# A change to a kernel

A Trainium2 kernel in raw Bass. Each change is traced through the code before it is run; then its result is given, and at the end why.

## The inputs

From the reference program:

~~~python
kernel_name = 'mk_adj_preln_d1_adj_256_ce24c2'
_drawn_inputs = setup_inputs
def setup_inputs(seed: int = 0):
    np.random.seed(seed)
    _w = jnp.asarray
    def _rec_inputs():
        import jax
        import jax.numpy as jnp
        _gk = jax.random.key(seed)
        x = -0.000929 + 1 * jax.random.normal(jax.random.fold_in(_gk, 1), (8192, 256), jnp.float32)
        _a = jax.random.bernoulli(jax.random.fold_in(_gk, 2), 0.000488281, (8192, 8192))
        adj = _a.astype(jnp.int32)
        return x, adj
    x, adj = _rec_inputs()
    def _L0_gnn_setup():
        import jax, jax.numpy as jnp
        import numpy as np
        N, IN_F, H, D = (4096, 256, 4, 64)
        NEG_SLOPE = 0.2
        key = jax.random.key(seed)
        ks = jax.random.split(key, 8)
        s_w = 1.0 / np.sqrt(H * D)
        s_u = 1.0
        return {'inputs': jax.random.normal(ks[0], (N, IN_F), jnp.float32), 'adj_mat': jax.random.randint(ks[1], (N, N), 0, 2, jnp.int32), 'weight': jax.random.normal(ks[2], (IN_F, H * D), jnp.float32) * s_w, 'weight_u': jax.random.normal(ks[3], (H, D, 1), jnp.float32) * s_u, 'weight_v': jax.random.normal(ks[4], (H, D, 1), jnp.float32) * s_u, 'bias': jax.random.normal(ks[5], (1, H * D), jnp.float32) * s_w, 'proj_w': jax.random.normal(ks[6], (H * D, IN_F), jnp.float32) * (1.0 / np.sqrt(IN_F)), 'proj_b': jax.random.normal(ks[7], (H * D,), jnp.float32) * (1.0 / np.sqrt(IN_F))}
    _L0_gnn_all = _L0_gnn_setup()
    _L0_gnn_in = {k: v for k, v in _L0_gnn_all.items() if k in ('weight', 'weight_u', 'weight_v', 'bias', 'proj_w', 'proj_b', )}
    del _L0_gnn_all
    return {
        "x": x,
        "adj": adj,
        "L0_gnn_weight": _L0_gnn_in["weight"],
        "L0_gnn_weight_u": _L0_gnn_in["weight_u"],
        "L0_gnn_weight_v": _L0_gnn_in["weight_v"],
        "L0_gnn_bias": _L0_gnn_in["bias"],
        "L0_gnn_proj_w": _L0_gnn_in["proj_w"],
        "L0_gnn_proj_b": _L0_gnn_in["proj_b"],
    }
def setup_inputs(seed=0):
    import zlib
    import numpy as np
    out = dict(_drawn_inputs(seed))
    spreads = {}
    factors = {}
    for name, (base, spread) in spreads.items():
        noise = np.random.default_rng([zlib.crc32(name.encode()), seed]).standard_normal(out[name].shape)
        drawn = base * np.exp(spread * noise) if base else spread * noise
        out[name] = jnp.asarray(drawn.astype(out[name].dtype))
    for name, factor in factors.items():
        out[name] = (out[name] * factor).astype(out[name].dtype)
    return out
~~~

## The kernel

This version passes the check below. Parts that the changes do not touch are left out, as marked.

~~~python
from contextlib import ExitStack
import concourse.bass as bass
from concourse import mybir
ALU = mybir.AluOpType
ACT = mybir.ActivationFunctionType
F32 = mybir.dt.float32
BF16 = mybir.dt.bfloat16
I32 = mybir.dt.int32
U32 = mybir.dt.uint32
AX_X = mybir.AxisListType.X
P = 128
SLOTS = 16
OWN = 5
SPILL = SLOTS - OWN
BLOCKS = OWN + 1
BITS = 8
LOAD = 4
UNITS = 4
HELD = 6
GS = 2
ALONE = 4
RING = 3
FIRST = 16
LAST = 16383
NEG = -1e30
SLOPE = 0.2
EPS = 1e-5
class Steps:
    def __init__(self, sem):
        self.sem, self.n = sem, 0
    def __call__(self, ins):
        ins.then_inc(self.sem, 1)
        self.n += 1
        return self.n
def gat_kernel(nc, x, adj, weight, weight_u, weight_v, bias, proj_wT, proj_b, out):
    N, D = x.shape
    H, HD = weight_u.shape[0], weight_u.shape[1]
    HF = H * HD
    KC = D // P
    TILES = N // P
    WORDS = N // BITS
    ROWS_STEP = P // BITS
    UT = BITS // UNITS
    BANKS = WORDS // 512
    CANDS = 64
    SEG = WORDS // (CANDS // 8)
    ROW = HF + H
    LOADS = TILES // LOAD
    assert 2 * N - 1 == LAST and LOADS == FIRST
    groups = [(t, GS) for t in range(0, TILES - ALONE, GS)] + [(t, 1) for t in range(TILES - ALONE, TILES)]
    G = len(groups)
    counts = [2, 1] * (G // 2 - 2) + [1] * (ALONE - 1)
    counts += [0] * (G + 2 - len(counts))
    assert sum(counts) == TILES - FIRST
    picks = [list(range(FIRST + sum(counts[:g]), FIRST + sum(counts[:g + 1]))) for g in range(G + 2)]
    for g in range(1, G):
        assert FIRST + sum(counts[:g]) >= groups[g][0] + groups[g][1]
    gathers = [sum(BLOCKS * groups[q][1] for q in range(g % RING, g + 1, RING)) for g in range(G)]
    R_OFF, R_ROW, R_F2, R_F1 = SLOTS, SLOTS + 1, SLOTS + 2, SLOTS + 2 + H
    REC = R_F1 + H
    SENT = R_F1 - OWN
    E_OFF, E_ROW, E_F2 = R_OFF - OWN, R_ROW - OWN, R_F2 - OWN
    with ExitStack() as ctx:
        def sb(name, shape, dt=F32):
            return ctx.enter_context(nc.sbuf_tensor(name, shape, dt))
        def ps(name, shape):
            return ctx.enter_context(nc.psum_tensor(name, shape, F32))
        def sem(name):
            return ctx.enter_context(nc.semaphore(name))
        table = nc.dram_tensor("support_table", (N, ROW), F32, kind="Internal").ap()
        adj_raw = sb("adj_raw", [P, HELD, UT, WORDS], I32)
        base = sb("base", [P, TILES, HF])
        record = sb("record", [P, TILES, REC])
        seg_top = sb("seg_top", [P, CANDS // 8])
        spilled = sb("spilled", [P, TILES], BF16)
        out_tile = sb("out_tile", [P, 4, HF])
        WIDE = RING * GS * BLOCKS * ROW
        att = sb("att", [P, WIDE])
        gathered = att[:, :].rearrange("p (r b k c) -> p r b k c", r=RING, b=GS, k=BLOCKS)
        XN = 2 * LOAD * D
        x_in = att[:, 0:XN].rearrange("p (b i d) -> p b i d", b=2, i=LOAD)
        xhat = att[:, XN:2 * XN].rearrange("p (b i d) -> p b i d", b=2, i=LOAD)
        SN = 2 * 2 * LOAD * ROW
        stage = att[:, 2 * XN:2 * XN + SN].rearrange("p (b h i c) -> p b h i c", b=2, h=2, i=LOAD)
        assert 2 * XN + SN <= WIDE
        uv_tmp = out_tile[:].rearrange("p (q c) d -> p q c d", q=2)
        ident = sb("ident", [P, P])
        ones_f = sb("ones_f", [P, 1])
        ones_b = sb("ones_b", [P, 1], BF16)
        before = sb("before", [P, P], BF16)
        minus_mid = sb("minus_mid", [P, P], BF16)
        w_all = sb("w_all", [P, KC, 2, ROW])
        uv_row = sb("uv_row", [P, 2, HF])
        bias_row = sb("bias_row", [P, HF])
        projb_row = sb("projb_row", [P, HF])
        eps_col = sb("eps_col", [P, 1])
        pack_w = sb("pack_w", [P, BITS, P], BF16)
        pack_i = sb("pack_i", [P, 1], I32)
        pack_blk = sb("pack_blk", [P, ROWS_STEP])
        ones_row = sb("ones_row", [2, P], BF16)
        place = sb("place", [2, WORDS], BF16)
        place_hi = sb("place_hi", [2, WORDS], BF16)
        bit_mask = sb("bit_mask", [P, BITS], I32)
        bit_code = sb("bit_code", [P, BITS], I32)
        bit_ramp = sb("bit_ramp", [P, BITS], I32)
        bit_one = sb("bit_one", [P, BITS], I32)
        edge_odd = sb("edge_odd", [P, P])
        edge_at = sb("edge_at", [P, 1])
        slot_no = sb("slot_no", [P, SPILL])
        row_no = sb("row_no", [P, P])
        hT = sb("hT", [P, 2, KC * P])
        stats = sb("stats", [P, LOAD, 6])
        mean_var = sb("mean_var", [P, LOAD, 2])
        std = sb("std", [P, LOAD])
        rstd = sb("rstd", [P, LOAD])
        cand = sb("cand", [P, CANDS])
        cand_rest = sb("cand_rest", [P, CANDS])
        words = sb("words", [P, 2, SLOTS])
        words_i = sb("words_i", [P, 2 * SLOTS], I32)
        marks = sb("marks", [P, 2 * SLOTS, BITS], I32)
        codes_i = sb("codes_i", [P, 2 * SLOTS, BITS], I32)
        codes = sb("codes", [P, 2, SLOTS * BITS])
        codes_rest = sb("codes_rest", [P, SLOTS * BITS])
        held = sb("held", [P, GS, SPILL])
        slot_pen = sb("slot_pen", [P, RING, GS, SPILL])
        mid = sb("mid", [P, GS])
        reach = sb("reach", [P, GS])
        distance = sb("distance", [P, GS, P])
        onehot = sb("onehot", [P, 2, GS, P])
        onehotT = sb("onehotT", [P, 2, GS, P])
        edge_rec = sb("edge_rec", [P, 2, GS, SENT])
        edge_slot = sb("edge_slot", [P, GS])
        slot_hot = sb("slot_hot", [P, 2, GS, SPILL])
        slot_nbr = sb("slot_nbr", [P, GS, SPILL])
        edge_nbr = sb("edge_nbr", [P, GS])
        idx = sb("idx", [P, RING, GS, BLOCKS], U32)
        score = sb("score", [P, GS, BLOCKS, H])
        void = sb("void", [P, GS, BLOCKS, H])
        score_slot = sb("score_slot", [P, GS, SPILL, H])
        row_score = sb("row_score", [P, GS, SLOTS, H])
        row_max = sb("row_max", [P, GS, H])
        row_ref = sb("row_ref", [P, GS, H])
        shifted = sb("shifted", [P, GS, BLOCKS, H])
        denom = sb("denom", [P, GS, H])
        rdenom = sb("rdenom", [P, GS, H])
        missed = sb("missed", [P, 4])
        verdict = sb("verdict", [1, 4])
        flag = sb("flag", [1, 1], I32)
        ps_words0 = ps("ps_words0", [P, WORDS])
# ... lines 150 to 159 left out
        def buffer_of(t):
            return 0 if t <= FIRST else (t - FIRST) % 2
# ... lines 162 to 176 left out
        s_rows_out = [sem(f"table_rows_out{b}") for b in range(2)]
        s_adj_in = [sem(f"adj_in{b}") for b in range(HELD)]
        s_adj_used = sem("adj_used")
        s_words_seen = sem("words_seen")
# ... lines 181 to 211 left out
        d_f1 = sem("dense_f1_spread")
        d_chain = [sem("dense_max_chain"), sem("dense_sum_chain")]
        d_shift = sem("dense_shifted")
        d_exp = sem("dense_exp")
        d_expT = sem("dense_exp_transposed")
        d_expT_sb = sem("dense_exp_transposed_in_sbuf")
        d_sup_in = sem("dense_support_in")
        d_part = sem("dense_partial_product")
        d_acc = sem("dense_accumulated")
        d_tail = sem("dense_tail_chain")
        d_out = sem("dense_out_ready")
        d_stored = sem("dense_out_stored")
        adj_low = adj_raw[:].rearrange("p u s e -> p (u s e)").bitcast(mybir.dt.float8e4).rearrange(
            "p (u s e o) -> p u s e o", u=HELD, s=UT, o=4)[:, :, :, :, 0]
        dn_adj = adj_raw[:, 0:UNITS].rearrange("p u s e -> p (u s e)")
        dn_adjf = att[:, 0:P]
        dn_diag, dn_s, dn_zero, dn_e, dn_eT = (
            att[:, P + q * H * P:P + (q + 1) * H * P].rearrange("p (h m) -> p h m", h=H) for q in range(5))
        dn_rest = att[:, P + 5 * H * P:]
        dn_acc = dn_rest[:, 0:HF]
        dn_sup = dn_rest[:, HF:2 * HF]
        dn_max, dn_part, dn_ref, dn_den, dn_rden = (
            dn_rest[:, 2 * HF + q * H:2 * HF + (q + 1) * H] for q in range(5))
        dn_ones = dn_rest[:, 3 * HF:3 * HF + P]
        ps_f1 = ps_words0[:, 0:H * P].rearrange("p (h m) -> p h m", h=H)
        ps_eT = ps_words0[:, 512:512 + H * P].rearrange("p (h m) -> p h m", h=H)
        adj_v = adj.rearrange("(T u s n) (m e) -> T u (n m) s e", u=UNITS, s=UT, n=ROWS_STEP, m=BITS)
        x_v = x.rearrange("(g i p) d -> g p i d", i=LOAD, p=P)
        table_v = table.rearrange("(g i p) d -> g p i d", i=LOAD, p=P)
        out_v = out.rearrange("(t p) d -> t p d", p=P)
        adj_rows = adj.rearrange("(t p) m -> t p m", p=P)
        table_rows = table[:, 0:HF].rearrange("(t p) d -> t p d", p=P)
        POOL_CONSTS = 22
        W_LOADS = 2 * KC + 4
        block = ctx.enter_context(nc.Block())
        @block.sync
        def _(sp):
            def load_x(g):
                if g >= 2:
                    sp.wait_ge(s_xhat, LOAD * (g - 1))
                    sp.wait_ge(s_basev, LOAD * (g - 1))
                sp.dma_start(x_in[:, g % 2], x_v[g]).then_inc(s_x_in[g % 2], 16)
            def load_adj(t):
                for u in range(UNITS):
                    n = UNITS * t + u
                    if n >= HELD:
                        sp.wait_ge(s_adj_used, n - HELD + 1)
                    sp.dma_start(adj_raw[:, n % HELD], adj_v[t, u]).then_inc(s_adj_in[n % HELD], 16)
            load_x(0)
            for dst, src in ((uv_row[:, 0, :], weight_u.rearrange("h d o -> o (h d)")),
                             (uv_row[:, 1, :], weight_v.rearrange("h d o -> o (h d)")),
                             (bias_row[:, :], bias),
                             (projb_row[:, :], proj_b.rearrange("(o d) -> o d", o=1))):
                sp.dma_start(dst, src.to_broadcast([P, HF])).then_inc(s_w_in, 16)
            for c in range(KC):
                sp.dma_start(w_all[:, c, 0, 0:HF], proj_wT[c * P:(c + 1) * P, :]).then_inc(s_w_in, 16)
                sp.dma_start(w_all[:, c, 1, 0:HF], weight[c * P:(c + 1) * P, :]).then_inc(s_w_in, 16)
            load_adj(0)
            load_x(1)
            load_adj(1)
            for g in range(2, LOADS):
                load_adj(g)
                load_x(g)
            for t in range(LOADS, TILES):
                load_adj(t)
            for b in range(4):
                sp.wait_ge(s_stored[b], 16 * (TILES // 4))
            sp.wait_ge(s_flag, 1)
            with sp.If(sp.value_load(flag[0:1, 0:1], min_val=0, max_val=1) > 0):
                with sp.Fori(0, TILES) as i:
                    sp.wait_ge(d_init, i + 1)
                    sp.dma_start(dn_adj, adj_rows[i]).then_inc(d_adj_in, 16)
                    with sp.Fori(0, TILES) as c:
                        sp.wait_ge(d_acc, TILES * i + c + i + 1)
                        sp.dma_start(dn_sup, table_rows[c]).then_inc(d_sup_in, 16)
                    sp.wait_ge(d_out, i + 1)
                    sp.dma_start(out_v[i], out_tile[:, 0, :]).then_inc(d_stored, 16)
                sp.wait_ge(d_stored, 16 * TILES)
        @block.tensor
        def _(pe):
            def transposes(t):
                pe.wait_ge(s_xhat, t + 1)
                if t >= 2:
                    pe.wait_ge(s_hT, t - 1)
                for c in range(KC):
                    mm = nc.tensor.transpose(ps_t[t % 2][:, c * P:(c + 1) * P],
                                             xhat[:, t // LOAD % 2, t % LOAD, c * P:(c + 1) * P], ident[:])
                mm.then_inc(s_xT, 1)
            def project(t):
                pe.wait_ge(s_hT, t + 1)
                if t >= 2:
                    pe.wait_ge(s_staged, t - 1)
                for half in range(2):
                    for c in range(KC):
                        mm = nc.tensor.matmul(ps_proj[t % 2][:, half, 0:ROW], hT[:, t % 2, c * P:(c + 1) * P],
                                              w_all[:, c, half, :], start=(c == 0), stop=(c == KC - 1))
                mm.then_inc(s_proj, 1)
            def pack_places(t):
                if buffer_of(t) == 1 and t == FIRST + 1:
                    pe.wait_ge(s_staged, TILES)
                elif t > 0:
                    pe.wait_ge(s_words_seen, t if t <= FIRST else t - 1)
                for k in range(BANKS):
                    nc.tensor.matmul(ps_words[buffer_of(t)][:, k * 512:(k + 1) * 512], ones_row[:],
                                     place[:, k * 512:(k + 1) * 512], start=True, stop=False)
            def pack_unit(t, u):
                n = UNITS * t + u
                pe.wait_ge(s_adj_in[n % HELD], 16 * (n // HELD + 1))
                for s in range(UT):
                    for k in range(BANKS):
                        mm = nc.tensor.matmul(ps_words[buffer_of(t)][:, k * 512:(k + 1) * 512],
                                              pack_w[:, u * UT + s, :], adj_low[:, n % HELD, s, k * 512:(k + 1) * 512],
                                              start=False, stop=(u == UNITS - 1 and s == UT - 1))
                mm.then_inc(s_adj_used, 1)
            pe.wait_ge(s_pool_const, POOL_CONSTS)
            pe.wait_ge(s_dve_const, 10)
            pack_places(0)
            for u in range(UNITS):
                pack_unit(0, u)
            pe.wait_ge(s_w_in, 16 * W_LOADS)
            pe.wait_ge(s_uv, 2 * KC)
            for g in range(LOADS):
                for q in range(LOAD + 1):
                    if q < LOAD:
                        transposes(LOAD * g + q)
                    if q > 0:
                        project(LOAD * g + q - 1)
                    if q == 1:
                        pack_places(g + 1)
                    if q > 0:
                        pack_unit(g + 1, q - 1)
            def offsets(g):
                first, size = groups[g]
                pe.wait_ge(s_spilled, g + 1)
                if g > 0:
                    pe.wait_ge(s_rec_sb, g)
                nc.tensor.matmul(ps_list[:, 0:size], before[:], spilled[:, first:first + size], start=True, stop=True)
                nc.tensor.matmul(ps_list[:, GS:GS + size], minus_mid[:], spilled[:, first:first + size],
                                 start=True, stop=True).then_inc(s_offset, 1)
            def edge_records(g):
                first, size = groups[g]
                pe.wait_ge(s_onehot, g + 1)
                pe.wait_ge(s_filed, g + 1)
                for b in range(size):
                    mm = nc.tensor.matmul(ps_rec[:, b], onehot[:, g % 2, b], record[:, first + b, OWN:R_F1],
                                          start=True, stop=True)
                mm.then_inc(s_rec, 1)
            def row_scores(g):
                pe.wait_ge(s_score, g + 1)
                for b in range(groups[g][1]):
                    mm = nc.tensor.matmul(ps_row[:, b].rearrange("p k h -> p (k h)"), onehotT[:, g % 2, b],
                                          score_slot[:, b].rearrange("p k h -> p (k h)"), start=True, stop=True)
                mm.then_inc(s_row, 1)
            def edge_refs(g):
                pe.wait_ge(s_ref, g + 1)
                for b in range(groups[g][1]):
                    mm = nc.tensor.matmul(ps_ref[:, b], onehot[:, g % 2, b], row_ref[:, b], start=True, stop=True)
                mm.then_inc(s_refe, 1)
            def aggregate(g):
                first, size = groups[g]
                if g > 0:
                    pe.wait_ge(s_out, first)
                for b in range(size):
                    pe.wait_ge(s_weighted, first + b + 1)
                    for k in range(BLOCKS):
                        mm = nc.tensor.matmul(ps_agg[:, b, 0:ROW], ident[:] if k < OWN else onehotT[:, g % 2, b],
                                              gathered[:, g % RING, b, k], start=(k == 0), stop=(k == BLOCKS - 1))
                    mm.then_inc(s_agg, 1)
            pe.wait_ge(s_staged, TILES)
            offsets(0)
            for g in range(G + 1):
                new = [t + 1 for t in picks[g] if t + 1 < TILES]
                for t in new[0:1]:
                    pack_places(t)
                    for u in range(UNITS // 2):
                        pack_unit(t, u)
                if g < G:
                    edge_records(g)
                if g > 0:
                    row_scores(g - 1)
                for t in new[0:1]:
                    for u in range(UNITS // 2, UNITS):
                        pack_unit(t, u)
                if g > 0:
                    edge_refs(g - 1)
                for t in new[1:]:
                    pack_places(t)
                    for u in range(UNITS):
                        pack_unit(t, u)
                if g + 1 < G:
                    offsets(g + 1)
                if g > 0:
                    aggregate(g - 1)
                if g == G:
                    pe.wait_ge(s_check, 1)
                    nc.tensor.matmul(ps_list[0:1, 0:1], missed[:, 2:3], ones_f[:], start=True, stop=True)
                    nc.tensor.matmul(ps_list[0:1, 64:64 + TILES], ones_b[:], spilled[:], start=True,
                                     stop=True).then_inc(s_missed, 1)
            pe.wait_ge(s_flag, 1)
            with pe.If(pe.value_load(flag[0:1, 0:1], min_val=0, max_val=1) > 0):
                def spread_f1(n):
                    pe.wait_ge(d_diag, n + 1)
                    nc.tensor.matmul(ps_f1, dn_ones, dn_diag, start=True, stop=True).then_inc(d_f1, 1)
                with pe.Fori(0, TILES) as i:
                    with pe.Fori(0, TILES) as c:
                        spread_f1(2 * TILES * i + c)
                    with pe.Fori(0, TILES) as c:
                        spread_f1(2 * TILES * i + TILES + c)
                        pe.wait_ge(d_exp, TILES * i + c + 1)
                        for h in range(H):
                            mm = nc.tensor.transpose(ps_eT[:, h, :], dn_e[:, h, :], ident[:])
                        mm.then_inc(d_expT, 1)
                        pe.wait_ge(d_sup_in, 16 * (TILES * i + c + 1))
                        pe.wait_ge(d_expT_sb, TILES * i + c + 1)
                        for h in range(H):
                            mm = nc.tensor.matmul(ps_agg[:, 0, h * HD:(h + 1) * HD], dn_eT[:, h, :],
                                                  dn_sup[:, h * HD:(h + 1) * HD], start=True, stop=True)
                        mm.then_inc(d_part, 1)
        @block.scalar
        def _(act):
            step = Steps(s_act)
            def deviation(g):
                act.wait_ge(s_stats, g + 1)
                nc.scalar.activation(std[:], mean_var[:, :, 1], ACT.Sqrt, bias=eps_col[:, 0:1]).then_inc(s_std, 1)
            def transposed(t):
                act.wait_ge(s_xT, t + 1)
                if t >= 2:
                    act.wait_ge(s_proj, t - 1)
                nc.scalar.activation(hT[:, t % 2, :], ps_t[t % 2][:, 0:KC * P], ACT.Relu).then_inc(s_hT, 1)
            def staged(t):
                act.wait_ge(s_proj, t + 1)
                nc.scalar.activation(stage[:, t // LOAD % 2, :, t % LOAD, :], ps_proj[t % 2][:, :, 0:ROW],
                                     ACT.Copy).then_inc(s_staged, 1)
            act.wait_ge(s_dve_const, 10)
            deviation(0)
            for g in range(LOADS):
                for q in range(LOAD + 1):
                    if q < LOAD:
                        transposed(LOAD * g + q)
                    if q == 1 and g >= 2:
                        act.wait_ge(s_based, LOAD * (g - 1))
                        act.wait_ge(s_rows_out[g % 2], 16 * (g // 2))
                    if q > 0:
                        staged(LOAD * g + q - 1)
                    if q == 2 and g + 1 < LOADS:
                        deviation(g + 1)
                act.wait_ge(s_staged, LOAD * (g + 1))
                act.dma_start(table_v[g], stage[:, g % 2, 1]).then_inc(s_rows_out[g % 2], 16)
            def clear(g):
                size = groups[g][1]
                if g >= RING:
                    last, n = groups[g - RING]
                    act.wait_ge(s_agg, last + n)
                nc.scalar.activation(gathered[:, g % RING, 0:size, :, HF:],
                                     row_no[:, 0:size * BLOCKS * H].rearrange("p (b k h) -> p b k h", b=size, k=BLOCKS),
                                     ACT.Copy, scale=0.0, bias=NEG).then_inc(s_cleared, 1)
            def distances(g):
                first, size = groups[g]
                act.wait_ge(s_spilled, g + 1)
                if g > 0:
                    act.wait_ge(s_onehot, g)
# ... lines 473 to 484 left out
            def record_edges(g):
                size = groups[g][1]
                act.wait_ge(s_rec, g + 1)
                if g >= 2:
                    act.wait_ge(s_score, g - 1)
                nc.scalar.activation(edge_rec[:, g % 2, 0:size], ps_rec[:, 0:size], ACT.Copy).then_inc(s_rec_sb, 1)
            def exponential(g):
                size = groups[g][1]
                act.wait_ge(s_shifted, g + 1)
                for b in range(size):
                    last = nc.scalar.activation(gathered[:, g % RING, b, :, HF:], shifted[:, b], ACT.Exp)
                last.then_inc(s_exp, 1)
            def store_out(g):
                first, size = groups[g]
                for t in range(first, first + size):
                    act.wait_ge(s_out, t + 1)
                    act.dma_start(out_v[t], out_tile[:, t % 4, :]).then_inc(s_stored[t % 4], 16)
# ... lines 502 to 573 left out
            def gather(g, b, k):
                pool.indirect_dma_start(gathered[:, g % RING, b, k, :], None, table,
                                        bass.IndirectOffsetOnAxis(idx[:, g % RING, b, k:k + 1], 0),
                                        bounds_check=N - 1, oob_is_err=False).then_inc(s_gather[g % RING], 16)
            def gather_own(g):
                pool.wait_ge(s_idx_own, g + 1)
                pool.wait_ge(s_cleared, g + 1)
                for b in range(groups[g][1]):
                    for k in range(OWN):
                        gather(g, b, k)
            def gather_spill(g):
                pool.wait_ge(s_idx_spill, g + 1)
                for b in range(groups[g][1]):
                    gather(g, b, OWN)
# ... lines 588 to 591 left out
        def _(dve):
# ... lines 593 to 595 left out
            def after(n):
                dve.wait_ge(s_dve, n)
# ... lines 598 to 631 left out
            def pick_words(t, at):
                ps = ps_words[buffer_of(t)]
                dve.wait_ge(s_adj_used, UNITS * (t + 1))
                for s in range(CANDS // 8):
                    last = v.max(cand[:, s * 8:(s + 1) * 8], ps[:, s * SEG:(s + 1) * SEG])
                last.then_inc(s_words_seen, 1)
                dve.wait_ge(s_words_seen, t + 1)
                v.tensor_tensor(seg_top[:], seg_top[:], cand[:, 7::8], ALU.max)
                after(step(v.max(words[:, at, 0:8], cand[:])))
                after(step(v.match_replace(cand_rest[:], words[:, at, 0:8], cand[:], 0.0)))
                return step(v.max(words[:, at, 8:16], cand_rest[:]))
# ... lines 643 to 658 left out
                    after(step(v.match_replace(codes_rest[:], record[:, t, 0:8], codes[:, b], 0.0)))
                    n = step(v.max(record[:, t, 8:16], codes_rest[:]))
                return n
            for g in range(LOADS):
                dve.wait_ge(s_x_in[g % 2], 16 * (g // 2 + 1))
                if g > 0:
                    dve.wait_ge(s_std, g)
                for q in range(LOAD):
                    last = v.bn_stats(stats[:, q, :], x_in[:, g % 2, q, :])
                after(step(last))
                for q in range(LOAD):
                    last = v.bn_aggr(mean_var[:, q, :], stats[:, q, :])
                last.then_inc(s_stats, 1)
                dve.wait_ge(s_stats, g + 1)
                dve.wait_ge(s_std, g + 1)
                after(step(v.reciprocal(rstd[:], std[:])))
                if g >= 2:
                    dve.wait_ge(s_xT, LOAD * (g - 1))
                for q in range(LOAD):
                    v.tensor_scalar(xhat[:, g % 2, q, :], x_in[:, g % 2, q, :], mean_var[:, q, 0:1],
                                    rstd[:, q:q + 1], ALU.subtract, ALU.mult).then_inc(s_xhat, 1)
                picked = split_words(g, 1, pick_words(g, 0))
            def list_own(g):
                first, size = groups[g]
                after(picked)
                if g > 0:
                    dve.wait_ge(s_slot_pen, g)
                nbr = record[:, first:first + size, 0:SLOTS]
                n = step(v.tensor_single_scalar(held[:, 0:size], nbr[:, :, OWN:], 0.0, ALU.is_gt))
                if g >= RING:
                    dve.wait_ge(s_gather[g % RING], 16 * gathers[g - RING])
                v.tensor_scalar(idx[:, g % RING, 0:size, 0:OWN], nbr[:, :, 0:OWN], -1.0, float(LAST), ALU.mult,
                                ALU.add).then_inc(s_idx_own, 1)
                after(n)
                with nc.allow_low_precision(reason="counts up to 11 are exact"):
                    v.tensor_reduce(spilled[:, first:first + size], held[:, 0:size], AX_X,
                                    ALU.add).then_inc(s_spilled, 1)
            def one_hot(g):
                size = groups[g][1]
                dve.wait_ge(s_distance, g + 1)
                for b in range(size):
                    last = v.tensor_scalar(onehot[:, g % 2, b], distance[:, b], reach[:, b:b + 1], None, ALU.is_lt)
                last.then_inc(s_onehot, 1)
            def list_spill(g):
                size = groups[g][1]
                rec = edge_rec[:, g % 2, 0:size]
                hot = slot_hot[:, g % 2, 0:size]
                dve.wait_ge(s_rec_sb, g + 1)
                after(step(v.tensor_scalar(edge_slot[:, 0:size], rec[:, :, E_OFF], -1.0, edge_at[:, 0:1], ALU.mult,
                                           ALU.add)))
                after(step(v.tensor_tensor(hot, slot_no[:].unsqueeze(1).to_broadcast([P, size, SPILL]),
                                           edge_slot[:, 0:size].unsqueeze(2).to_broadcast([P, size, SPILL]),
                                           ALU.is_equal)))
                after(step(v.tensor_tensor(slot_nbr[:, 0:size], hot, rec[:, :, 0:SPILL], ALU.mult)))
                after(step(v.tensor_reduce(edge_nbr[:, 0:size], slot_nbr[:, 0:size], AX_X, ALU.add)))
                v.tensor_scalar(idx[:, g % RING, 0:size, OWN], edge_nbr[:, 0:size], -1.0, float(LAST), ALU.mult,
                                ALU.add).then_inc(s_idx_spill, 1)
                for b in range(size):
                    v.tensor_scalar(onehotT[:, g % 2, b], row_no[:], rec[:, b, E_ROW:E_ROW + 1], None, ALU.is_equal)
            def scores(g):
                first, size = groups[g]
                rows = gathered[:, g % RING, 0:size]
                sc, vd = score[:, 0:size], void[:, 0:size]
                dve.wait_ge(s_gather[g % RING], 16 * gathers[g])
                f2 = record[:, first:first + size, R_F2:R_F1]
                v.tensor_tensor(sc[:, :, 0:OWN], rows[:, :, 0:OWN, HF:],
                                f2.unsqueeze(2).to_broadcast([P, size, OWN, H]), ALU.add)
                after(step(v.tensor_tensor(sc[:, :, OWN], rows[:, :, OWN, HF:],
                                           edge_rec[:, g % 2, 0:size, E_F2:], ALU.add)))
                flat = sc.rearrange("p b k h -> p (b k h)")
                after(step(v.scalar_tensor_tensor(flat, flat, SLOPE, flat, ALU.mult, ALU.max)))
                vflat = vd.rearrange("p b k h -> p (b k h)")
                after(step(v.tensor_single_scalar(vflat, flat, 0.0, ALU.is_equal)))
                own = row_score[:, 0:size, 0:OWN].rearrange("p b k h -> p b (k h)")
                v.scalar_tensor_tensor(own, vd[:, :, 0:OWN].rearrange("p b k h -> p b (k h)"), NEG,
                                       sc[:, :, 0:OWN].rearrange("p b k h -> p b (k h)"), ALU.mult, ALU.add)
                after(step(v.scalar_tensor_tensor(sc[:, :, OWN], vd[:, :, OWN], NEG, sc[:, :, OWN], ALU.mult,
                                                  ALU.add)))
                v.tensor_tensor(score_slot[:, 0:size],
                                slot_hot[:, g % 2, 0:size].unsqueeze(3).to_broadcast([P, size, SPILL, H]),
                                sc[:, :, OWN].unsqueeze(2).to_broadcast([P, size, SPILL, H]),
                                ALU.mult).then_inc(s_score, 1)
            def row_maximum(g):
                size = groups[g][1]
                dve.wait_ge(s_row, g + 1)
                dve.wait_ge(s_slot_pen, g + 1)
                after(step(v.tensor_tensor(row_score[:, 0:size, OWN:], ps_row[:, 0:size],
                                           slot_pen[:, g % RING, 0:size].unsqueeze(3).to_broadcast(
                                               [P, size, SPILL, H]), ALU.add)))
                after(step(v.tensor_reduce(row_max[:, 0:size], row_score[:, 0:size].rearrange("p b k h -> p b h k"),
                                           AX_X, ALU.max)))
                flat = row_max[:, 0:size].rearrange("p b h -> p (b h)")
                v.scalar_tensor_tensor(row_ref[:, 0:size].rearrange("p b h -> p (b h)"), flat, 0.1 * NEG, flat,
                                       ALU.is_gt, ALU.mult).then_inc(s_ref, 1)
            def shift(g):
                size = groups[g][1]
                dve.wait_ge(s_ref, g + 1)
                if g > 0:
                    dve.wait_ge(s_exp, g)
                v.tensor_tensor(shifted[:, 0:size, 0:OWN], row_score[:, 0:size, 0:OWN],
                                row_ref[:, 0:size].unsqueeze(2).to_broadcast([P, size, OWN, H]), ALU.subtract)
                dve.wait_ge(s_refe, g + 1)
                v.tensor_tensor(shifted[:, 0:size, OWN], score[:, 0:size, OWN], ps_ref[:, 0:size],
                                ALU.subtract).then_inc(s_shifted, 1)
            def weigh(g):
                dve.wait_ge(s_exp, g + 1)
                for b in range(groups[g][1]):
                    rows = gathered[:, g % RING, b]
                    r = rows[:, :, 0:HF].rearrange("p k (h d) -> p k h d", h=H)
                    v.tensor_tensor(r, r, rows[:, :, HF:].unsqueeze(3).to_broadcast([P, BLOCKS, H, HD]),
                                    ALU.mult).then_inc(s_weighted, 1)
            def output(g):
                first, size = groups[g]
                dve.wait_ge(s_agg, first + size)
                after(step(v.tensor_single_scalar(denom[:, 0:size], ps_agg[:, 0:size, HF:ROW], 0.5, ALU.max)))
                after(step(v.reciprocal(rdenom[:, 0:size], denom[:, 0:size])))
                for b in range(size):
                    t = first + b
                    if t >= 4:
                        dve.wait_ge(s_stored[t % 4], 16 * (t // 4))
                    for h in range(H):
                        cols = slice(h * HD, (h + 1) * HD)
                        last = v.scalar_tensor_tensor(out_tile[:, t % 4, cols], ps_agg[:, b, cols],
                                                      rdenom[:, b, h:h + 1], base[:, t, cols], ALU.mult, ALU.add)
                    last.then_inc(s_out, 1)
            dve.wait_ge(s_based, TILES)
            list_own(0)
            for g in range(G + 2):
                if g < G:
                    one_hot(g)
                if 0 < g <= G:
                    scores(g - 1)
                n = picked
                for at, t in enumerate(picks[g][0:1]):
                    n = pick_words(t, at)
                if g < G:
                    list_spill(g)
                if g >= 2:
                    output(g - 2)
                if 0 < g <= G:
                    row_maximum(g - 1)
                for at, t in enumerate(picks[g][1:]):
                    n = pick_words(t, at + 1)
                if 0 < g <= G:
                    shift(g - 1)
                if picks[g]:
                    picked = split_words(picks[g][0], len(picks[g]), n)
                if g + 1 < G:
                    list_own(g + 1)
                if 0 < g <= G:
                    weigh(g - 1)
                if g == G - 1:
                    after(picked)
                    v.tensor_reduce(missed[:, 0:1], record[:, :, SLOTS - 1], AX_X, ALU.max)
                    after(step(v.tensor_reduce(missed[:, 1:2], seg_top[:], AX_X, ALU.max)))
                    after(step(v.tensor_single_scalar(missed[:, 1:2], missed[:, 1:2], float(WORDS), ALU.is_ge)))
                    v.tensor_tensor(missed[:, 2:3], missed[:, 1:2], missed[:, 0:1], ALU.add).then_inc(s_check, 1)
            dve.wait_ge(s_missed, 1)
            v.tensor_single_scalar(verdict[:, 0:1], ps_list[0:1, 0:1], 0.0, ALU.not_equal)
            after(step(v.tensor_reduce(verdict[:, 1:2], ps_list[0:1, 64:64 + TILES], AX_X, ALU.max)))
            after(step(v.tensor_single_scalar(verdict[:, 2:3], verdict[:, 1:2], float(P), ALU.is_gt)))
            v.tensor_tensor(flag[:], verdict[:, 0:1], verdict[:, 2:3], ALU.max).then_inc(s_flag, 1)
            dve.wait_ge(s_flag, 1)
            with dve.If(dve.value_load(flag[0:1, 0:1], min_val=0, max_val=1) > 0):
                LINKS = [8, 8]
                def dense_scores(i, c, second, link):
                    n = 2 * TILES * i + TILES * second + c
                    v.tensor_copy(dn_adjf, dn_adj[:, bass.ds(c * P, P)])
                    v.tensor_tensor(dn_diag, ident[:].unsqueeze(1).to_broadcast([P, H, P]),
                                    record[:, bass.ds(c, 1), R_F1:].rearrange("p o h -> p h o").to_broadcast([P, H, P]),
                                    ALU.mult).then_inc(d_diag, 1)
                    dve.wait_ge(d_f1, n + 1)
                    link(v.tensor_tensor(dn_s, ps_f1, record[:, bass.ds(i, 1), R_F2:R_F1].rearrange(
                        "p o h -> p h o").to_broadcast([P, H, P]), ALU.add))
                    link(v.scalar_tensor_tensor(dn_s, dn_s, SLOPE, dn_s, ALU.mult, ALU.max))
                    link(v.tensor_tensor(dn_s, dn_s, dn_adjf.unsqueeze(1).to_broadcast([P, H, P]), ALU.mult))
                    link(v.tensor_scalar(dn_zero, dn_s, 0.0, NEG, ALU.is_equal, ALU.mult))
                    link(v.tensor_tensor(dn_s, dn_s, dn_zero, ALU.add))
                def chain(at, second):
                    n = [0]
                    def link(ins):
                        n[0] += 1
                        ins.then_inc(d_chain[second], 1)
                        dve.wait_ge(d_chain[second], LINKS[second] * at + n[0])
                    return n, link
                with dve.Fori(0, TILES) as i:
                    v.memset(dn_acc, 0.0).then_inc(d_tail, 1)
                    v.memset(dn_den, 0.0).then_inc(d_tail, 1)
                    v.memset(dn_max, NEG).then_inc(d_tail, 1)
                    v.memset(dn_ones, 1.0).then_inc(d_tail, 1)
                    dve.wait_ge(d_tail, 7 * i + 4)
                    dve.sem_inc(d_init)
                    dve.sem_inc(d_acc)
                    dve.wait_ge(d_adj_in, 16 * (i + 1))
                    dve.sem_inc(s_gate_dve)
                    with dve.Fori(0, TILES) as c:
                        n, link = chain(TILES * i + c, 0)
                        dense_scores(i, c, 0, link)
                        link(v.tensor_reduce(dn_part, dn_s, AX_X, ALU.max))
                        link(v.tensor_tensor(dn_max, dn_max, dn_part, ALU.max))
                        link(v.scalar_tensor_tensor(dn_ref, dn_max, 0.1 * NEG, dn_max, ALU.is_gt, ALU.mult))
                        assert n[0] == LINKS[0]
                    with dve.Fori(0, TILES) as c:
                        at = TILES * i + c
                        n, link = chain(at, 1)
                        dense_scores(i, c, 1, link)
                        v.tensor_tensor(dn_s, dn_s, dn_ref.unsqueeze(2).to_broadcast([P, H, P]),
                                        ALU.subtract).then_inc(d_shift, 1)
                        dve.wait_ge(d_exp, at + 1)
                        link(v.tensor_reduce(dn_part, dn_e, AX_X, ALU.add))
                        link(v.tensor_tensor(dn_den, dn_den, dn_part, ALU.add))
                        dve.wait_ge(d_part, at + 1)
                        link(v.tensor_tensor(dn_acc, dn_acc, ps_agg[:, 0, 0:HF], ALU.add))
                        assert n[0] == LINKS[1]
                        dve.sem_inc(d_acc)
                    v.tensor_single_scalar(dn_den, dn_den, 0.5, ALU.max).then_inc(d_tail, 1)
                    dve.wait_ge(d_tail, 7 * i + 5)
                    v.reciprocal(dn_rden, dn_den).then_inc(d_tail, 1)
                    dve.wait_ge(d_tail, 7 * i + 6)
                    v.tensor_tensor(dn_acc.rearrange("p (h d) -> p h d", h=H), dn_acc.rearrange("p (h d) -> p h d", h=H),
                                    dn_rden.unsqueeze(2).to_broadcast([P, H, HD]), ALU.mult).then_inc(d_tail, 1)
                    dve.wait_ge(d_tail, 7 * i + 7)
                    v.tensor_tensor(out_tile[:, 0, :], dn_acc,
                                    base[:, bass.ds(i, 1), :].rearrange("p o d -> p (o d)"), ALU.add).then_inc(d_out, 1)
                    dve.wait_ge(d_stored, 16 * (i + 1))
def kernel(x, adj, L0_gnn_weight, L0_gnn_weight_u, L0_gnn_weight_v, L0_gnn_bias, L0_gnn_proj_w, L0_gnn_proj_b):
    import numpy as _np
    import concourse.bacc as _bacc
    from concourse import mybir as _mybir
    from concourse.bass_utils import run_bass_kernel_spmd as _run
    nc = _bacc.Bacc("TRN2", target_bir_lowering=False, num_devices=1)
    given = {"x": x, "adj": adj, "weight": L0_gnn_weight, "weight_u": L0_gnn_weight_u,
             "weight_v": L0_gnn_weight_v, "bias": L0_gnn_bias,
             "proj_wT": _np.asarray(L0_gnn_proj_w).T, "proj_b": L0_gnn_proj_b}
    arrays, args = {}, []
    for name, a in given.items():
        a = _np.ascontiguousarray(a)
        arrays[f"in_{name}"] = a
        args.append(nc.dram_tensor(f"in_{name}", a.shape, _mybir.dt.from_np(a.dtype), kind="ExternalInput").ap())
    out = nc.dram_tensor("out", tuple(x.shape), F32, kind="ExternalOutput").ap()
    gat_kernel(nc, *args, out)
    r = _run(nc, [arrays], core_ids=[0])
    return r.results[0]["out"]
~~~

## The check

Each version is built for the chip and then run in the instruction-level simulator with its race detector on. The run must end, and the outputs must be finite and agree with the reference within bounds. A version can fail by a data race, a semaphore race, a deadlock, NaN or inf, wrong values, a read of memory that it has not written, or a refusal by the build. The simulator fills memory that was never written with NaN and refuses most reads of bytes that still belong to an earlier tile.

## Change 1, to the kernel above

~~~diff
--- before.py
+++ after.py
@@ -15,8 +15,8 @@
 BLOCKS = OWN + 1
 BITS = 8
 LOAD = 4
-UNITS = 4
-HELD = 6
+UNITS = 8
+HELD = 12
 GS = 2
 ALONE = 4
 RING = 3
@@ -339,7 +339,8 @@
                     if q == 1:
                         pack_places(g + 1)
                     if q > 0:
-                        pack_unit(g + 1, q - 1)
+                        for u in range((q - 1) * UNITS // LOAD, q * UNITS // LOAD):
+                            pack_unit(g + 1, u)
             def offsets(g):
                 first, size = groups[g]
                 pe.wait_ge(s_spilled, g + 1)
@@ -786,11 +787,11 @@
             for g in range(G + 2):
                 if g < G:
                     one_hot(g)
-                if 0 < g <= G:
-                    scores(g - 1)
                 n = picked
                 for at, t in enumerate(picks[g][0:1]):
                     n = pick_words(t, at)
+                if 0 < g <= G:
+                    scores(g - 1)
                 if g < G:
                     list_spill(g)
                 if g >= 2:
~~~

### Trace

1. Hunks in order.
   - `UNITS` 4→8 and `HELD` 6→12: these touch `UT`, `adj_raw`, `adj_low`, `dn_adj`, `adj_v`, the list `s_adj_in`, and the counts on `s_adj_used`.
   - The PE prologue calls `pack_unit` over a range of u, writing `ps_words` and raising `s_adj_used`.
   - On DVE, `scores(g - 1)` moves behind the first `pick_words` of a trip: `s_gather`, `s_score`, `cand`, `words`, `seg_top`, `score`.

2. Shapes. N=8192, WORDS=1024, TILES=64, BANKS=2, LOADS=16, and UT becomes 8//8=1. `adj_raw` was 6·2·1024·4 = 49152 bytes per partition and is now 12·1·1024·4 = 49152, so space is unchanged. In `adj_v`, u·s·n = 8·1·16 = 128 rows, so T=64; a unit is (n m)=128 partitions by 1 by 1024, which equals `adj_raw[:, n % HELD]`. `dn_adj` takes `0:UNITS`, 8·1·1024 = 8192 columns, one whole adjacency row. `adj_low` splits 12·1·1024·4 bytes and its moving operand stays 512 fp8 elements at step 4.

3. Does the weight index still cover every block once? `pack_w[:, u * UT + s, :]` gives u=0..7 with s=0, the eight BITS entries. `stop` falls at u=7, s=0. `pack_places` still opens both banks with `start=True`, one bank per 512 columns. The construction of `pack_w` is left out; its declared shape depends on BITS alone.

4. Prologue coverage. For q=1 the range is 0..1, q=2: 2..3, q=3: 4..5, q=4: 6..7. Tile g+1 gets eight increments. Tile 0 uses `range(UNITS)`; the main loop uses 0..3 then 4..7. `pick_words` waits for `UNITS * (t + 1)`: 8 for tile 0, 136 for tile 16, 512 for tile 63, exactly what PE produces.

5. Can slot reuse race? n=12 goes to slot 0 after `s_adj_used` ≥ 1, which the last matmul of unit 0 raises; matmuls complete in program order by the Trainium skill's tensor engine page, so both readers are done. Its reader waits `s_adj_in[0]` for 16·2. The last unit, n=511, has slot 7 and needs 16·43. Each slot has one DMA in flight, so no partial count from a second DMA can meet the wait.

6. Could SP stall in the prologue? `load_adj(2)` ends with n=23 and needs `s_adj_used` ≥ 12, that is tile 1 through u=3, packed at g=0, q=2. That needs `project(1)` on x group 0, already loaded, as is group 1. In general `load_adj(g)` needs 8g−4, reached in trip g−2 at q=2; before the change 4g−2 was reached at that same q. SP therefore advances before `load_x(g)` is needed.

7. Does the moved pick wait for something behind `scores(g - 1)`? At DVE g=1 it picks tile 18. PE packed 18 in trip 0 as `new[1:]`, after `pack_places(18)` waited for `s_words_seen` ≥ 17, met by tile 16's pick at DVE g=0. At g=2 `picks` is [19, 20]; tile 19 was `new[0]` of PE trip 1, whose second half follows `row_scores(0)`, fed by `scores(0)` in DVE trip 1. That is earlier than DVE trip 2. The last pick, tile 63, is likewise packed one PE trip before. No cycle arises.

8. Does PE trip g still progress? `row_scores(g - 1)` needs `s_score` ≥ g, raised after the pick; its preceding `pack_places` needs only picks from trip g−1. `edge_records(g)` needs `one_hot(g)`, still first. The second pick of trip 2, tile 20, needs tile 20 packed in PE trip 2, past `row_scores(1)`, and DVE has issued `scores(1)` by then.

9. Data hazards of the swap. `pick_words` writes `cand`, `cand_rest`, `words`, `seg_top`; `scores` writes `score`, `void`, `row_score`, `score_slot`. They are disjoint. `words[:, 0]` is rewritten after `split_words` (partly left out), whose result `list_own` awaits by `after(picked)`. The pick's last step number is kept in `n` for `split_words`, as before.

10. Neighbour `list_spill(g)` now follows `scores(g - 1)`. It writes `slot_hot[:, g % 2]` while scores reads the other half. Its `onehotT[:, g % 2]` rewrite is behind `s_rec_sb` ≥ g+1, and PE runs `edge_records(g)` after `aggregate(g - 2)`. `edge_rec` for g−1 is refilled only at g+1, after `s_score` ≥ g.

11. PSUM: pick of t reads one `ps_words` buffer while PE fills the other, and refill waits on `s_words_seen`. The placement of the second buffer is left out, but t=17 still waits `s_staged` for TILES. Six extra semaphores remain small against the 256 on the core, of which some are reserved.

12. Nothing found fails. The riskiest access is the earlier read of `ps_words`, closed by `dve.wait_ge(s_adj_used, UNITS * (t + 1))`. The forecast is a pass.

Verdict before the run: it passes the check (chance of passing: 88 in 100).

### Result

The version passed the check. It also gave the right result on a Trainium2 chip.

## Why change 1 passed

A near version deadlocked:

~~~text
DeadlockException: Deadlock detected!
simulate(): machine quiescent with 37 timeline(s) still parked — deadlock:
  core 0 I-102: parked on SemWait { wait: SyncWait { sync_type: semaphore, id: 130, ant_name: Some("adj_used"), wait_mode: sem_ge_imm, wait_value: Some(13), wait_reg: None }, receive_overhead_ns: 0 }
  core 0 I-1274: parked on SemWait { wait: SyncWait { sync_type: semaphore, id: 131, ant_name: Some("words_seen"), wait_mode: sem_ge_imm, wait_value: Some(2), wait_reg: None }, receive_overhead_ns: 29 }
[cut]
~~~

From that version to this one:

~~~diff
--- before.py
+++ after.py
@@ -340,5 +340,6 @@
                         pack_places(g + 1)
                     if q > 0:
-                        pack_unit(g + 1, q - 1)
+                        for u in range((q - 1) * UNITS // LOAD, q * UNITS // LOAD):
+                            pack_unit(g + 1, u)
             def offsets(g):
                 first, size = groups[g]
~~~

The easiest place to break was the PE prologue. With `UNITS = 8`, DVE's `pick_words` waits `dve.wait_ge(s_adj_used, UNITS * (t + 1))`, so every tile needs eight increments. The loop over `q` runs only four packing trips per group. `for u in range((q - 1) * UNITS // LOAD, q * UNITS // LOAD)` gives units 0–1, 2–3, 4–5, 6–7, so tile g+1 gets all eight.

The near version kept `pack_unit(g + 1, q - 1)`, packing units 0 to 3 only. Tile 0 gives 8 increments through `range(UNITS)` and tile 1 gives 4, so `s_adj_used` stops at 12. The message shows a wait on `adj_used` for 13: in `load_adj(3)`, 24 − 12 + 1 = 13 belongs to n = 24, the first unit of tile 3; as n = 23 needs 12 and passes, this is likely SP's load. The other printed wait, `words_seen` for 2, is PE's `pack_places(2)`: DVE cannot pick tile 1, since it needs 16 and has 12. So PE packs no more, and SP and DVE never move on. The rule, from the code: the increments must reach the awaited count. The message confirms the stop.

The trace in hindsight. The forecast was right. Step 4 decided it: two units in each of four trips give eight increments per tile, which the DVE wait needs. Step 11 is too broad: through tile 16 `buffer_of` returns 0, so the pick and the next fill share one buffer, and the fill is held back by the wait on `s_words_seen`. Step 12 names the DVE wait on `s_adj_used` as closing the riskiest read. Steps 3, 9 and 11 leaned on left-out lines: the construction of `pack_w`, `split_words`, and the second `ps_words` buffer. The pass settles these doubts for the check, and the correct result on the chip for that run.

To carry over. When a constant sets how many units a tile needs, check that each hand-spread loop still packs every unit once, by comparing its increments with the count that the consumer awaits.
